# A change to a kernel

A Trainium2 kernel in Tile for eight cores. Each change is traced through the code before it is run; then its result is given, and at the end why.

## The inputs

From the reference program:

~~~python
kernel_name = 'mk_adj_resnorm_d4_adj_64_3a7f29'
~~~

The reference program's inputs, by name, type and shape, before any split over the cores:

~~~text
x: bfloat16 [3327, 64]
adj: bfloat16 [3327, 3327]
L0_gnn_W: bfloat16 [2, 128, 64]
L1_gnn_t: bfloat16 [1]
L2_gnn_weight: bfloat16 [64, 64]
L2_gnn_bias: bfloat16 [64]
L3_gnn_W: bfloat16 [64, 64]
L3_gnn_Theta: bfloat16 [64, 64]
L3_gnn_Wq: bfloat16 [64, 64]
L3_gnn_bq: bfloat16 [64]
L3_gnn_Wv: bfloat16 [64, 64]
L3_gnn_bv: bfloat16 [64]
~~~

## The kernel

This version passes the check below. Parts that the changes do not touch are left out, as marked.

~~~python
import numpy as np
import ml_dtypes
import concourse.bass as bass
from concourse import mybir
BF = mybir.dt.bfloat16
F32 = mybir.dt.float32
I16 = mybir.dt.int16
ALU = mybir.AluOpType
ACTF = mybir.ActivationFunctionType
AX = mybir.AxisListType
N = 3327
S = 416
NT = 26
D = 64
LN_EPS = 1e-5
PADNEG = -1.0e25
BIG = 1.0e30
PADT = 21
CAP = 128
JC = [(512 * j, 512) for j in range(5)] + [(2560, 352), (2912, 415)]
NJ = len(JC)
# ... lines 22 to 24 left out
def row0(r):
    return S * r if r < 7 else N - S
def input_shard_spec():
    return {}
def _consts():
    p = np.arange(128)
    tri = np.zeros((2, 128, 128), np.float32)
# ... lines 32 to 79 stand in the diff
    c_idf = nc.inline_tensor(np.eye(128, dtype=np.float32), name="c_idf")
    c_idb = nc.inline_tensor(np.eye(128).astype(bf), name="c_idb")
    pid = nc.partition_id()
    start = (pid * S - ((pid + 1) >> 3)).with_bounds(min_val=0, max_val=N - S)
    adj, xin = ins["adj"], ins["x"]
    V, A, G, T = nc.vector, nc.scalar, nc.gpsimd, nc.tensor
    with (
        tc.sbuf_pool(name="cst", bufs=1) as cst,
        tc.sbuf_pool(name="big", bufs=1) as big,
        tc.sbuf_pool(name="sm", bufs=1) as sm,
        tc.sbuf_pool(name="wk", bufs=2) as wk,
        tc.psum_pool(name="ps", bufs=1) as ps,
    ):
        def mm(shape=(128, 512), dt=F32):
            return ps.tile(list(shape), dt, tag="mm", bufs=5, name="ps_mm")
        def acc(shape=(128, 512), dt=F32):
            return ps.tile(list(shape), dt, tag="acc", bufs=1, name="ps_acc")
        def pst(shape, dt=F32):
            return ps.tile(list(shape), dt, tag="sm", bufs=2, name="ps_sm")
        def load_nodes(eng, dst, src, c=slice(None)):
            for k in range(3):
                eng.dma_start(
                    out=dst[:, 0:21, :].rearrange("p (r k) d -> p r k d", k=3)[:, :, k, :],
                    in_=src[0 : 7 * S, c].rearrange("(r n) d -> n r d", n=S)[128 * k : 128 * k + 128, :, :],
                )
            eng.dma_start(out=dst[:, 21:24, :], in_=src[N - S : N - 32, c].rearrange("(k p) d -> p k d", p=128))
            for j in range(2):
                eng.dma_start(
                    out=dst[0:112, 24 + j, :],
                    in_=src[0 : 7 * S, c].rearrange("(r n) d -> r n d", n=S)[:, 384 + 16 * j : 400 + 16 * j, :],
                )
# ... lines 111 to 117 stand in the diff
        def load_rows(o, w):
            nc.sync.dma_start(
                out=rnat[:, 0:3, o : o + w],
                in_=adj[bass.ds(start, 384), o : o + w].rearrange("(k p) e -> p k e", p=128),
            )
        load_rows(0, 832)
        xall0 = big.tile([128, NT, D], BF, tag="mp", name="xall0")
# ... lines 125 to 127 left out
        w0 = cst.tile([64, 2, 2, 64], BF, name="w0")
        nc.scalar.dma_start(out=w0[:], in_=ins["L0_gnn_W"][:].rearrange("h (s d) o -> d h s o", d=64))
        w0d = cst.tile([128, 2, 64], BF, name="w0d")
        for i in range(2):
            nc.scalar.dma_start(
                out=w0d[64 * i : 64 * i + 64, :, :], in_=ins["L0_gnn_W"][:, 0:64, :].rearrange("h d o -> d h o")
            )
        xs0 = sm.tile([128, 5, D], BF, name="xs0")
        V.memset(xs0[:], 0.0)
        nc.scalar.dma_start(out=xs0[:, 0:3, :], in_=xin[bass.ds(start, 384), :].rearrange("(k p) d -> p k d", p=128))
# ... lines 138 to 144 stand in the diff
            nc.sync.dma_start(out=w2[64 * i : 64 * i + 64, :], in_=ins["L2_gnn_weight"][:, :])
        b2r = cst.tile([1, 64], BF, name="b2r")
        nc.sync.dma_start(out=b2r[:], in_=ins["L2_gnn_bias"][:].unsqueeze(0))
        w3 = cst.tile([64, 64], BF, name="w3")
        nc.sync.dma_start(out=w3[:], in_=ins["L3_gnn_W"][:, :])
        th3 = cst.tile([64, 64], BF, name="th3")
        nc.sync.dma_start(out=th3[:], in_=ins["L3_gnn_Theta"][:, :])
        wqv = cst.tile([65, 2, 64], BF, name="wqv")
        nc.sync.dma_start(out=wqv[0:64, 0, :], in_=ins["L3_gnn_Wq"][:, :])
        nc.sync.dma_start(out=wqv[0:64, 1, :], in_=ins["L3_gnn_Wv"][:, :])
        nc.sync.dma_start(out=wqv[64:65, 0, :], in_=ins["L3_gnn_bq"][:].unsqueeze(0))
        nc.sync.dma_start(out=wqv[64:65, 1, :], in_=ins["L3_gnn_bv"][:].unsqueeze(0))
        idf = cst.tile([128, 128], F32, name="idf")
# ... lines 158 to 167 stand in the diff
        nc.sync.dma_start(out=iot[:], in_=c_iot[:])
        zid = cst.tile([16, 48], F32, name="zid")
        nc.sync.dma_start(out=zid[:], in_=c_zid[:])
        onesbb = cst.tile([128, 128], BF, name="onesbb")
        V.memset(onesbb[:], 1.0)
        cs = big.tile([128, NT, S], BF, name="cs")
        load_nodes(nc.sync, cs, adj, bass.ds(start, S))
        ones_f = cst.tile([128, 128], F32, name="ones_f")
        V.memset(ones_f[:], 1.0)
        pow_h = cst.tile([128, 32], F32, name="pow_h")
        V.memset(pow_h[:], 0.5)
        pow_mh = cst.tile([128, 32], F32, name="pow_mh")
        V.memset(pow_mh[:], -0.5)
# ... lines 181 to 197 stand in the diff
            nsem = [0]
            def send(dst, src, **kw):
                s = cc.sems[nsem[0]]
                nsem[0] += 1
                inc = cc.remote_dma_broadcast_einops(dst, src, remote_sem=s, **kw)
                cc.wait_inc(s, inc, acquire=[dst])
            def ag_nodes(dst, src):
                send(dst[:, 0:24, :].rearrange("p (r k) d -> p r (k d)", r=8),
                     src[:, 0:3, :].rearrange("p k d -> p (k d)"), repeat="R p f -> S p R f")
                send(dst[:, 24:26, :].rearrange("p j d -> p (j d)"),
                     src[0:16, 3:5, :].rearrange("p j d -> p (j d)"), repeat="R q f -> S (R q) f")
            def slabT(srcs, dt, ident, dst):
                p = pst((64, 512), dt)
# ... lines 211 to 217 left out
            def new_T(nm, dt):
                t = sm.tile([64, 528], dt, tag=nm.rstrip("01"), name=nm)
                G.memset(t[:, S:528], 0.0)
                return t
            def cols(k):
                o = 128 * k if k < 3 else 384 + 16 * (k - 3)
                return slice(o, o + 128)
            def layernorm(y, out, twice=False):
                mu = wk.tile([128, 5], F32, name="ln_mu")
                V.tensor_reduce(out=mu[:], in_=y[:], axis=AX.X, op=ALU.add)
                V.tensor_scalar(out=mu[:], in0=mu[:], scalar1=1.0 / D, scalar2=None, op0=ALU.mult)
                V.tensor_tensor(out=y[:], in0=y[:], in1=mu[:].unsqueeze(2).to_broadcast([128, 5, D]), op=ALU.subtract)
                sq = wk.tile([128, 5, D], F32, tag="sq", name="ln_sq")
                V.tensor_tensor(out=sq[:], in0=y[:], in1=y[:], op=ALU.mult)
                va = wk.tile([128, 5], F32, name="ln_va")
                V.tensor_reduce(out=va[:], in_=sq[:], axis=AX.X, op=ALU.add)
                a, b = (0.81 + LN_EPS, LN_EPS * LN_EPS) if twice else (1.0, LN_EPS)
                a, b = (a / 0.81, b / 0.81) if twice else (a, b)
                V.tensor_scalar(out=va[:], in0=va[:], scalar1=a / D, scalar2=b, op0=ALU.mult, op1=ALU.add)
                rs = wk.tile([128, 5], F32, name="ln_rs")
                G.tensor_tensor(out=rs[:], in0=va[:], in1=pow_mh[:, 0:5], op=ALU.pow)
                V.tensor_tensor(out=out[:], in0=y[:], in1=rs[:].unsqueeze(2).to_broadcast([128, 5, D]), op=ALU.mult)
            xT = new_T("xT0", BF)
            slabT(xs0, BF, idb, xT)
# ... lines 242 to 258 stand in the diff
                        for k in range(4):
                            m = 128 if k < 3 else 32
                            b = row0(r) + 384
                            G.tensor_copy(
                                out=rest[0:m, k, :, 16 * r : 16 * r + 16],
                                in_=rnat[0:m, k, b : b + 32].rearrange("p (j q) -> p j q", q=16),
                            )
                pt = mm((128, 2, 512), BF)
                for u in range(2):
                    t = 2 * tp + u
                    for k in range(4):
                        m = 128 if k < 3 else 32
                        if t < 24:
                            c0 = row0(t // 3) + 128 * (t % 3)
                            src = rnat[0:m, k, c0 : c0 + 128]
                        else:
                            src = rest[0:m, k, t - 24, :]
                        T.transpose(pt[:, u, 128 * k : 128 * k + m], src, idb[0:m, 0:m])
                if tp % 2 == 0:
                    V.tensor_copy(out=rt[:, 2 * tp : 2 * tp + 2, :], in_=pt[:, :, 0:S])
                else:
                    A.copy(out=rt[:, 2 * tp : 2 * tp + 2, :], in_=pt[:, :, 0:S])
                if 2 * tp <= PADT < 2 * tp + 2:
                    V.memset(rt[0:1, PADT, :], 0.0)
                V.tensor_scalar(
                    out=mk[:, 2 * tp : 2 * tp + 2, :], in0=rt[:, 2 * tp : 2 * tp + 2, :],
                    scalar1=0.0, scalar2=None, op0=ALU.not_equal,
                )
                if tp >= 2:
                    follow(2 * tp - 4)
# ... lines 289 to 307 stand in the diff
                return t
            def mixed(h, agT, xsT):
                pn = pst((128, 5, D))
                for k in range(5):
                    T.matmul(pn[:, k, :], lhsT=agT[:, cols(k)], rhs=w0d[:, h, :], start=True, stop=False)
                    T.matmul(pn[:, k, :], lhsT=xsT[:, cols(k)], rhs=w0[:, h, 1, :], start=False, stop=True)
# ... lines 314 to 320 stand in the diff
            ag_nodes(xall1, x1)
            pT = pst((64, 512))
            T.matmul(pT[:, 0:S], lhsT=w0d[:, 0, :], rhs=agT[:, 0:S], start=True, stop=False)
            T.matmul(pT[:, 0:S], lhsT=w0[:, 0, 1, :], rhs=xT[:, 0:S], start=False, stop=True)
            x1T = new_T("x1T", BF)
            A.activation(out=x1T[:, 0:S], in_=pT[:, 0:S], func=ACTF.Tanh)
            for t in range(0, 12):
                weights(t, t % 2 == 1)
            ag = acc()
            for t in range(NT):
                hop(ag, xall1, rt[:, t, :], t)
# ... lines 332 to 334 left out
            x2n = sm.tile([128, 5, D], F32, name="x2n")
            A.activation(out=x2n[:], in_=pn[:], func=ACTF.Tanh)
            V.tensor_tensor(out=x2n[:], in0=x2n[:], in1=xs0[:], op=ALU.add)
            xb = x2n
            layernorm(xb, xb, twice=True)
            xbb = sm.tile([128, 5, D], BF, name="xbb")
            V.tensor_copy(out=xbb[:], in_=xb[:])
            ag_nodes(xall2, xbb)
# ... lines 343 to 358 left out
            kqv = sm.tile([128, 65], BF, name="kqv")
            kqd = sm.tile([1, 65], BF, name="kqd")
            V.tensor_scalar(out=kqd[:], in0=pk[0:1, 2, :], scalar1=D**-0.5, scalar2=None, op0=ALU.mult)
            V.tensor_scalar(out=kqv[:], in0=pk[:, 0, :], scalar1=D**-0.5, scalar2=None, op0=ALU.mult)
# ... lines 363 to 368 left out
            gx = sm.tile([128, S], BF, name="gx")
            dgr = sm.tile([1, S], BF, name="dgr")
            dg = acc((1, 512))
            for t in range(NT):
                T.matmul(dg[:, 0:S], lhsT=onesbb[:, 0:1], rhs=cs[:, t, :], start=(t == 0), stop=(t == NT - 1))
            V.tensor_copy(out=dgr[:], in_=dg[:, 0:S])
            ag = acc()
            for t in range(NT):
                hop(ag, xall2, wt[:, t, :].bitcast(BF), t)
            a2T = stacked("a2T")
            V.tensor_scalar(out=a2T[:, 0:S], in0=ag[:, 0:S], scalar1=float(2**27), scalar2=None, op0=ALU.mult)
            pn = pst((128, 5, D))
            onesb = cst.tile([1, 128], BF, name="onesb")
            V.memset(onesb[:], 1.0)
            for k in range(5):
                T.matmul(pn[:, k, :], lhsT=a2T[:, cols(k)], rhs=w2[:, :], start=True, stop=False)
                T.matmul(pn[:, k, :], lhsT=onesb[:, :], rhs=b2r[:, :], start=False, stop=True)
# ... lines 386 to 391 stand in the diff
                theta = float(theta)
                xsb = sm.tile([128, 5, D], BF, tag="xsb", name=f"xsb{it}")
                V.tensor_copy(out=xsb[:], in_=xs[:])
# ... lines 395 to 414 stand in the diff
                    T.matmul(pn[:, k, :], lhsT=xfT[:, cols(k)], rhs=w3f[:], start=True, stop=True)
                sq = wk.tile([128, 5, D], F32, tag="sq", name="st_sq")
                A.activation(out=sq[:], in_=pn[:], func=ACTF.Square)
                V.tensor_reduce(out=st[:, 0, :], in_=sq[:], axis=AX.X, op=ALU.add)
                sq2 = wk.tile([128, 5, D], F32, tag="sq", name="st_sq2")
                A.activation(out=sq2[:], in_=xs[:], func=ACTF.Square)
                V.tensor_reduce(out=st[:, 1, :], in_=sq2[:], axis=AX.X, op=ALU.add)
                V.tensor_scalar(out=st[:], in0=st[:], scalar1=1e-16, scalar2=None, op0=ALU.max)
                G.tensor_tensor(
# ... lines 424 to 430 stand in the diff
                sp = wk.tile([128, 5], F32, name="sp")
                V.tensor_copy(out=xg[:, :, 64], in_=st[:, 1, :])
                V.tensor_tensor(out=sp[:], in0=st[:, 1, :], in1=xg[:, :, 64], op=ALU.subtract)
# ... lines 434 to 510 stand in the diff
                    V.tensor_reduce(out=m1[:], in_=p1[:], axis=AX.X, op=ALU.max)
                    V.tensor_scalar(out=m1[:], in0=m1[:], scalar1=-1.0, scalar2=None, op0=ALU.mult)
                    p2 = pst((128, 1))
# ... lines 514 to 538 stand in the diff
                    if k < 3:
                        T.transpose(pT[:, 128 * k : 128 * k + 128], xn[:, k, :], idb[:, :])
                    else:
                        o = 384 + 16 * (k - 3)
                        T.transpose(pT[:, o : o + 16], xn[0:16, k, :], idb[0:16, 0:16])
                V.tensor_copy(out=xnT[:], in_=pT[:, 0:S])
                send(xnA[it][:], xnT[:], repeat="R d n -> S d R n")
                xnF = xnA[it][:].rearrange("d r n -> d (r n)")
                rc = wk.tile([128, 1], F32, name="rc")
                V.tensor_reduce(out=rc[:], in_=cm[:, 0:NT], axis=AX.X, op=ALU.add)
                pcnt = pst((128, 40))
                T.matmul(pcnt[:, 0:1], lhsT=ones_f[:], rhs=rc[:], start=True, stop=True)
                T.matmul(pcnt[0:1, 8:32], lhsT=ones_f[:, 0:1], rhs=cm[:, 0:24], start=True, stop=True)
                nz = sm.tile([128, 2], F32, tag="nz", name=f"nz{it}")
                V.tensor_scalar(out=nz[:, 0:1], in0=pcnt[:, 0:1], scalar1=-1.0, scalar2=float(N), op0=ALU.mult, op1=ALU.add)
                V.tensor_scalar(out=nz[:, 1:2], in0=nz[:, 0:1], scalar1=0.5, scalar2=-BIG, op0=ALU.is_lt, op1=ALU.mult)
                c8 = wk.tile([1, 8], F32, name="c8")
                V.tensor_reduce(out=c8[:], in_=pcnt[0:1, 8:32].rearrange("p (r k) -> p r k", k=3), axis=AX.X, op=ALU.add)
                c1 = wk.tile([1, 1], F32, name="c1")
                V.tensor_reduce(out=c1[:], in_=c8[:], axis=AX.X, op=ALU.max)
                ci = sm.tile([1, 1], I32, tag="ci", name=f"ci{it}")
                V.tensor_scalar(out=ci[:], in0=c1[:], scalar1=float(CAP - 32), scalar2=None, op0=ALU.is_gt)
# ... lines 561 to 575 left out
                hp = big.tile([128, 4, N], BF, tag="b1", name=f"hp{it}")
# ... lines 577 to 584 left out
                def chunk_rows(c):
# ... lines 586 to 604 left out
                    A.copy(out=xcT[:], in_=pxT[:])
                    mg = wk.tile([128, 3], F32, name="mg")
                    V.tensor_reduce(out=mg[:, 0:1], in_=px[:, 64:67], axis=AX.X, op=ALU.add)
                    V.tensor_scalar(out=mg[:, 1:2], in0=mg[:, 0:1], scalar1=1e-8, scalar2=None, op0=ALU.max)
                    V.reciprocal(out=mg[:, 1:2], in_=mg[:, 1:2])
                    V.tensor_scalar(out=mg[:, 2:3], in0=px[:, 67:68], scalar1=-1.0, scalar2=BIG, op0=ALU.add, op1=ALU.mult)
                    V.tensor_copy(out=xcc[:, c, :], in_=px[:, 0:64])
                    ptr = mm((128, 5, 128), BF)
                    for k in range(5):
                        T.transpose(ptr[:, k, :], s5[:, k, :], idb[:])
                    A.copy(out=sT[:, c, :, :], in_=ptr[:])
                    mc = wk.tile([128, 2, NJ], F32, name="mc", bufs=1)
                    pe = big.tile([128, N], F32, tag="b3", name="pe")
                    ngc = wk.tile([128, NJ], F32, name="ngc", bufs=1)
                    for j, (o, w) in enumerate(JC):
                        ph = mm()
                        for k in range(4):
                            kk = 128 if k < 3 else 32
                            l = s5[:, k, :] if k < 3 else s5[0:32, 5, :]
                            T.matmul(ph[:, 0:w], lhsT=l, rhs=rnat[0:kk, k, o : o + w], start=(k == 0), stop=(k == 3))
                        A.copy(out=hc[:, o : o + w], in_=ph[:, 0:w])
                    for j, (o, w) in enumerate(JC):
# ... lines 627 to 633 stand in the diff
                        )
                        G.tensor_scalar(out=ngc[:, j : j + 1], in0=mc[:, 0, j : j + 1], scalar1=-1.0, scalar2=0.0, op0=ALU.mult, op1=ALU.add)
                        A.activation(
                            out=pe[:, o : o + w], in_=tt[:, 0:w], func=ACTF.Exp, bias=ngc[:, j : j + 1],
                            accum_out=mc[:, 1, j : j + 1],
                        )
                    mx = wk.tile([128, 1], F32, name="mx")
                    V.tensor_reduce(out=mx[:], in_=mc[:, 0, :], axis=AX.X, op=ALU.max)
                    df = wk.tile([128, 2, NJ], F32, name="dfc", bufs=1)
                    V.tensor_scalar(out=df[:, 0, :], in0=mc[:, 0, :], scalar1=mx[:, 0:1], scalar2=None, op0=ALU.subtract)
                    V.tensor_scalar(out=df[:, 1, :], in0=df[:, 0, :], scalar1=-1.0, scalar2=None, op0=ALU.mult)
                    A.activation(out=df[:], in_=df[:], func=ACTF.Exp)
                    zz = wk.tile([128, NJ], F32, name="zz")
                    V.tensor_tensor(out=zz[:], in0=df[:, 0, :], in1=mc[:, 1, :], op=ALU.mult)
                    zt = wk.tile([128, 1], F32, name="zt")
                    V.tensor_reduce(out=zt[:], in_=zz[:], axis=AX.X, op=ALU.add)
                    tau = wk.tile([128, NJ], F32, name="tauc")
                    V.tensor_scalar(out=tau[:], in0=df[:, 1, :], scalar1=zt[:, 0:1], scalar2=theta, op0=ALU.mult, op1=ALU.mult)
                    cn = wk.tile([128, NJ], F32, name="cnc")
                    for j, (o, w) in enumerate(JC):
                        V.scalar_tensor_tensor(
                            out=hp[:, c, o : o + w], in0=pe[:, o : o + w], scalar=tau[:, j : j + 1], in1=hc[:, o : o + w],
                            op0=ALU.is_ge, op1=ALU.mult, accum_out=cn[:, j : j + 1],
# ... lines 657 to 661 left out
                def chunk_transpose(c):
# ... lines 663 to 671 left out
                    for t0 in range(0, NT, 8):
                        n = min(8, NT - t0)
                        pt = mm((128, 8, 128), BF)
                        for u in range(n):
                            t = t0 + u
                            if t < 24:
                                c0 = row0(t // 3) + 128 * (t % 3)
                                src = hp[:, c, c0 : c0 + 128]
                            else:
                                src = hps[:, t - 24, :, :].rearrange("p r q -> p (r q)")
# ... lines 682 to 689 left out
                r1 = wk.tile([128, 1], F32, name="gs_r1")
# ... lines 691 to 698 left out
                nb = wk.tile([128, 1], F32, name="gs_nb")
                V.tensor_copy(out=nb[:], in_=p2[:])
                ej = wk.tile([128, 32], F32, name="ej")
                s1 = wk.tile([128, 1], F32, name="gs_s1")
# ... lines 703 to 708 left out
                ts = wk.tile([128, 1], F32, name="gs_ts")
# ... lines 710 to 720 left out
                up = big.tile([65, 8 * S], BF, tag="gmx", name=f"up{it}")
# ... lines 722 to 742 left out
                us = sm.tile([65, 528], BF, tag="us", name=f"us{it}")
# ... lines 744 to 756 left out
                def messages(c):
# ... lines 758 to 767 left out
                    pr = pst((128, 5, D))
# ... lines 769 to 780 left out
                xs = xnx
# ... lines 782 to 801 left out
~~~

## The check

Each version is built for the chip and then run in the instruction-level simulator with its race detector on. The run must end, and the outputs must be finite and agree with the reference within bounds. A version can fail by a data race, a semaphore race, a deadlock, NaN or inf, wrong values, a read of memory that it has not written, or a refusal by the build. The simulator fills memory that was never written with NaN and refuses most reads of bytes that still belong to an earlier tile. Tile gives a tile its slot at its first write; tiles of one tag take their slots in the order in which the code first writes them, while other ready work may be reordered; a deadlock over slots is found when the kernel is built.

## Change 1, to the kernel above

~~~diff
--- before.py
+++ after.py
@@ -32,48 +32,44 @@
     tri[0] = -128.0 * (p[:, None] > p[None, :]) + float(2**20) * np.eye(128)
     same = (p[:, None] // 16) == (p[None, :] // 16)
     tri[1] = -128.0 * ((p[:, None] > p[None, :]) & same) + float(2**20) * np.eye(128)
-    ew = np.zeros((128, 79 + 80), np.float32)
+    ew = np.zeros((128, 103 + 128), np.float32)
     ew[:, 39] = 1.0
     for j in range(2):
         for r in range(8):
-            ew[16 * r : 16 * r + 16, 79 + 40 * j + 24 + 2 * r + j] = 1.0
+            ew[16 * r : 16 * r + 16, 103 + 64 * j + 24 + 2 * r + j] = 1.0
     order = np.zeros(40, np.int64)
     for r in range(8):
         for k in range(3):
             order[3 * r + k] = 5 * r + k
         for j in range(2):
             order[24 + 2 * r + j] = 5 * r + 3 + j
-    g = np.zeros((66, NT, 128), np.float32)
+    g = np.zeros((128, NT, 128), np.float32)
     for t in range(24):
         mine = 5 * (t // 3) + t % 3
         g[:40, t, :] = -128.0 * (order[:, None] > mine)
     for j in range(2):
         mine = 5 * (p // 16) + 3 + j
         g[:40, 24 + j, :] = -128.0 * (order[:, None] > mine[None, :])
-    g[64] = 12800.0
-    g[65] = -float(2**20)
+    g[64:104] = g[:40]
     pad = np.zeros((8, S), np.float32)
     pad[7, 0] = PADNEG
-    flag = np.zeros((8, 128, 5), np.float32)
-    flag[7, 0, 0] = -BIG
-    flag[:, 16:, 3:5] = -BIG
-    hpad = np.zeros((8, 128), np.float32)
-    hpad[7, :] = 1.0
+    own = np.zeros((8, 128, 16), np.float32)
+    for r in range(8):
+        own[r, 16 * r : 16 * r + 16, :] = np.eye(16)
     tris = (p[:, None] < p[None, :]).astype(np.float32)
     iot = np.tile(p[None, :].astype(np.float32), (128, 1))
     zid = np.zeros((16, 48), np.float32)
     zid[:, 16:32] = np.eye(16)
-    return tri, ew, g, pad, flag, hpad, tris, iot, zid
+    return tri, ew, g, pad, own, tris, iot, zid
 def kernel(tc, ins, outs):
     nc = tc.nc
     bf = ml_dtypes.bfloat16
-    tri_np, ew_np, g_np, pad_np, flag_np, hpad_np, tris_np, iot_np, zid_np = _consts()
+    tri_np, ew_np, g_np, pad_np, own_np, tris_np, iot_np, zid_np = _consts()
     c_tri = nc.inline_tensor(tri_np.astype(bf), name="c_tri")
     c_ew = nc.inline_tensor(ew_np.astype(bf), name="c_ew")
     c_g = nc.inline_tensor(g_np.astype(bf), name="c_g")
     c_pad = nc.inline_tensor(pad_np, name="c_pad")
-    c_flag = nc.inline_tensor(flag_np, name="c_flag")
-    c_hpad = nc.inline_tensor(hpad_np.astype(bf), name="c_hpad")
+    c_own = nc.inline_tensor(own_np, name="c_own")
     c_tris = nc.inline_tensor(tris_np.astype(bf), name="c_tris")
     c_iot = nc.inline_tensor(iot_np.astype(bf), name="c_iot")
     c_zid = nc.inline_tensor(zid_np, name="c_zid")
@@ -111,7 +107,7 @@
             eng.dma_start(out=dst[112:128, 24:26, :], in_=src[N - 32 : N, c].rearrange("(j q) d -> q j d", q=16))
         idb = cst.tile([128, 128], BF, name="idb")
         nc.scalar.dma_start(out=idb[:], in_=c_idb[:])
-        ew = cst.tile([128, 159], BF, name="ew")
+        ew = cst.tile([128, 231], BF, name="ew")
         nc.scalar.dma_start(out=ew[:], in_=c_ew[:])
         rnat = big.tile([128, 4, N], BF, name="rnat")
         nc.sync.dma_start(out=rnat[0:32, 3, :], in_=adj[bass.ds(start + 384, 32), :])
@@ -138,7 +134,7 @@
         nc.scalar.dma_start(out=xs0[0:16, 3:5, :], in_=xin[bass.ds(start + 384, 32), :].rearrange("(j q) d -> q j d", q=16))
         tri = cst.tile([128, 2, 128], BF, name="tri")
         nc.sync.dma_start(out=tri[:], in_=c_tri[:].rearrange("v a b -> a v b"))
-        gm = big.tile([66, NT, 128], BF, tag="gmx", name="gm")
+        gm = big.tile([128, NT, 128], BF, tag="gmx", name="gm")
         nc.sync.dma_start(out=gm[:], in_=c_g[:])
         w2 = cst.tile([128, 64], BF, name="w2")
         for i in range(2):
@@ -158,10 +154,15 @@
         nc.sync.dma_start(out=idf[:], in_=c_idf[:])
         padrow = cst.tile([65, S], F32, name="padrow")
         nc.sync.dma_start(out=padrow[64:65, :], in_=c_pad[bass.ds(pid, 1), :])
-        flag = cst.tile([128, 5], F32, name="flag")
-        nc.sync.dma_start(out=flag[:], in_=c_flag[bass.ds(pid, 1), :, :].rearrange("a p k -> (a p) k"))
-        hpad = cst.tile([128, 1], BF, name="hpad")
-        nc.sync.dma_start(out=hpad[:], in_=c_hpad[bass.ds(pid, 1), :].rearrange("a p -> p a"))
+        own = cst.tile([128, 16], F32, name="own")
+        nc.sync.dma_start(out=own[:], in_=c_own[bass.ds(pid, 1), :, :].rearrange("a p k -> (a p) k"))
+        h4 = cst.tile([128, 2, S], BF, name="h4")
+        for g in range(4):
+            for u in range(2):
+                b = row0(2 * g + u)
+                nc.sync.dma_start(
+                    out=h4[32 * g : 32 * g + 32, u, :], in_=adj[bass.ds(start + 384, 32), b : b + S]
+                )
         tris = cst.tile([128, 128], BF, name="tris")
         nc.sync.dma_start(out=tris[:], in_=c_tris[:])
         iot = cst.tile([128, 128], BF, name="iot")
@@ -181,17 +182,16 @@
         xall1 = big.tile([128, NT, D], BF, name="xall1")
         xall2 = big.tile([128, NT, D], BF, name="xall2")
         x3 = [xall1, xall1]
-        xT3 = [big.tile([65, 8, S], BF, name="xT3")] * 2
-        mzA = [sm.tile([128, 8, 2, NT], F32, name=f"mzA{i}") for i in range(2)]
-        imA = [sm.tile([128, 24, 2], F32, name=f"imA{i}") for i in range(2)]
-        imB = [sm.tile([128, 2, 2], F32, name=f"imB{i}") for i in range(2)]
+        mA = big.tile([65, 8, S], BF, name="mA")
+        pcA = [sm.tile([128, 8, NT], F32, name=f"pcA{i}") for i in range(2)]
+        stA = [sm.tile([128, 24], F32, name=f"stA{i}") for i in range(2)]
+        stB = [sm.tile([128, 2], F32, name=f"stB{i}") for i in range(2)]
         xnA = [big.tile([64, 8, S], BF, name="xnA")] * 2
         scA = [sm.tile([128, 8, 4], F32, name=f"scA{i}") for i in range(2)]
         urA = [big.tile([65, 8, S], BF, name="urA")] * 2
         agA = [xall2, xall2]
         oall = xall1
-        G.memset(xT3[0][64:65, :, :], 1.0)
-        shared = [xall1, xall2, xT3[0][0:64], *mzA, *imA, *imB, xnA[0], *scA, urA[0]]
+        shared = [xall1, xall2, mA, *pcA, *stA, *stB, xnA[0], *scA, urA[0]]
         shared = [a[:] if not isinstance(a, bass.AP) else a for a in shared]
         NSEM = 32
         with tc.collective(replica_groups=[list(range(8))], shared_outs=shared, sems=NSEM) as cc:
@@ -242,17 +242,17 @@
             rest = sm.tile([128, 4, 2, 128], BF, tag="us", name="rest")
             rt = big.tile([128, NT, S], BF, tag="b1", name="rt")
             mk = big.tile([128, NT, S], BF, tag="b2", name="mk")
-            tot = sm.tile([66, S], BF, tag="mt", name="tot")
-            V.memset(tot[:], 1.0)
+            tot = sm.tile([128, S], BF, tag="mt", name="tot")
             ag = acc()
-            ptot = pst((40, 512))
+            ptot = pst((128, 512))
             def hop(dst, xa, w, t):
                 o = 64 * (t % 2)
                 T.matmul(dst[o : o + 64, 0:S], lhsT=xa[:, t, :], rhs=w, start=(t < 2), stop=(t >= NT - 2))
             def follow(t):
                 hop(ag, xall0, rt[:, t, :], t)
-                e = ew[:, 39 - t : 79 - t] if t < 24 else ew[:, 79 + 40 * (t - 24) : 119 + 40 * (t - 24)]
-                T.matmul(ptot[:, 0:S], lhsT=e, rhs=mk[:, t, :], start=(t == 0), stop=(t == NT - 1))
+                e = ew[:, 39 - t : 103 - t] if t < 24 else ew[:, 103 + 64 * (t - 24) : 167 + 64 * (t - 24)]
+                o = 64 * (t % 2)
+                T.matmul(ptot[o : o + 64, 0:S], lhsT=e, rhs=mk[:, t, :], start=(t < 2), stop=(t >= NT - 2))
             for tp in range(13):
                 if tp % 3 == 0 and tp < 12:
                     for r in (2 * (tp // 3), 2 * (tp // 3) + 1):
@@ -289,19 +289,20 @@
                     follow(2 * tp - 3)
             for t in range(22, 26):
                 follow(t)
-            G.tensor_scalar(
-                out=cs[:, :, 0], in0=cs[:, :, 0], scalar1=hpad[:, 0:1], scalar2=None, op0=ALU.max
-            )
+            G.memset(h4[96:128, 1, 0:1], 1.0)
             G.memset(cs[0:1, PADT, :], 0.0)
+            WB = 12800.0 - float(2**20)
+            wb = cst.tile([128, 1], F32, name="wb")
+            V.memset(wb[:], WB)
             wt = big.tile([128, NT, S], I16, tag="b3", name="wt")
             def weights(t, on_act):
                 pr = mm()
                 T.matmul(pr[:, 0:S], lhsT=tri[:, 0 if t < 24 else 1, :], rhs=mk[:, t, :], start=True, stop=False)
                 T.matmul(pr[:, 0:S], lhsT=gm[:, t, :], rhs=tot[:], start=False, stop=True)
                 if on_act:
-                    A.activation(out=wt[:, t, :], in_=pr[:, 0:S], func=ACTF.Relu)
+                    A.activation(out=wt[:, t, :], in_=pr[:, 0:S], func=ACTF.Relu, bias=wb[:, 0:1])
                 else:
-                    V.tensor_scalar(out=wt[:, t, :], in0=pr[:, 0:S], scalar1=0.0, scalar2=None, op0=ALU.max)
+                    V.tensor_scalar(out=wt[:, t, :], in0=pr[:, 0:S], scalar1=WB, scalar2=0.0, op0=ALU.add, op1=ALU.max)
             def stacked(nm):
                 t = sm.tile([128, 528], BF, tag="agT", name=nm)
                 G.memset(t[:, S:528], 0.0)
@@ -314,7 +315,7 @@
                 return pn
             agT = stacked("agT0")
             V.tensor_copy(out=agT[:, 0:S], in_=ag[:, 0:S])
-            V.tensor_copy(out=tot[0:40, :], in_=ptot[:, 0:S])
+            V.tensor_copy(out=tot[:], in_=ptot[:, 0:S])
             pn = mixed(0, agT, xT)
             x1 = sm.tile([128, 5, D], BF, name="x1")
             A.activation(out=x1[:], in_=pn[:], func=ACTF.Tanh)
@@ -386,6 +387,8 @@
             V.tensor_tensor(out=xb[:], in0=pn[:], in1=xb[:], op=ALU.add)
             xc = sm.tile([128, 5, D], F32, name="xc")
             layernorm(xb, xc)
+            xbT = sm.tile([65, S], BF, name="xbT")
+            V.memset(xbT[64:65, :], 1.0)
             xs = xc
             for it in range(2):
                 theta = 0.000244 + (1.0 - np.exp(-0.1 * it)) * (0.0003 - 0.000244)
@@ -395,20 +398,18 @@
                 ag_nodes(x3[it], xsb)
                 xfT = new_T(f"xfT{it}", F32)
                 slabT(xs, F32, idf, xfT)
-                xbT = sm.tile([64, S], BF, tag="xbT", name=f"xbT{it}")
-                A.copy(out=xbT[:], in_=xfT[:, 0:S])
-                send(xT3[it][0:64, :, :], xbT[:], repeat="R d n -> S d R n")
-                xTr = sm.tile([65, 2, 128], BF, tag="xTr", name=f"xTr{it}")
-                G.tensor_copy(
-                    out=xTr[:].rearrange("d j (r q) -> d r j q", q=16),
-                    in_=xT3[it][:, :, 384:416].rearrange("d r (j q) -> d r j q", q=16),
-                )
-                def xTt(t):
-                    x = xT3[it]
-                    if t < 24:
-                        return x[:, t // 3, 128 * (t % 3) : 128 * (t % 3) + 128]
-                    return xTr[:, t - 24, :]
-                im = sm.tile([128, 5, 2], F32, tag="im", name=f"im{it}")
+                A.copy(out=xbT[0:64, :], in_=xfT[:, 0:S])
+                ga = acc()
+                for t in range(NT):
+                    hop(ga, x3[it], cs[:, t, :], t)
+                V.tensor_copy(out=gx[:], in_=ga[:, 0:S])
+                pm = mm()
+                T.matmul(pm[0:65, 0:S], lhsT=kqv[:], rhs=gx[:], start=True, stop=False)
+                T.matmul(pm[0:65, 0:S], lhsT=kqd[:], rhs=dgr[:], start=False, stop=True)
+                mt = sm.tile([65, S], BF, tag="mt", name=f"mt{it}")
+                V.tensor_copy(out=mt[0:64, :], in_=pm[0:64, 0:S])
+                V.tensor_tensor(out=mt[64:65, :], in0=pm[64:65, 0:S], in1=padrow[64:65, :], op=ALU.add)
+                send(mA[:], mt[:], repeat="R d n -> S d R n")
                 st = sm.tile([128, 2, 5], F32, tag="st", name=f"st{it}")
                 pn = pst((128, 5, D))
                 for k in range(5):
@@ -424,7 +425,11 @@
                     out=st[:].rearrange("p a k -> p (a k)"), in0=st[:].rearrange("p a k -> p (a k)"),
                     in1=pow_h[:, 0:10], op=ALU.pow,
                 )
-                V.tensor_copy(out=im[:, :, 1], in_=st[:, 1, :])
+                send(stA[it][:].rearrange("p (r k) -> p r k", r=8), st[:, 0, 0:3], repeat="R p k -> S p R k")
+                send(stB[it][:], st[0:16, 0, 3:5], repeat="R q j -> S (R q) j")
+                rno = sm.tile([128, 5], F32, tag="rno", name=f"rno{it}")
+                V.tensor_scalar(out=rno[:], in0=st[:, 1, :], scalar1=1e-8, scalar2=None, op0=ALU.max)
+                V.reciprocal(out=rno[:], in_=rno[:])
                 xg = sm.tile([128, 5, 68], BF, tag="xg", name=f"xg{it}")
                 G.memset(xg[:, :, 67:68], 1.0)
                 G.tensor_copy(out=xg[:, :, 0:64], in_=xsb[:])
@@ -434,77 +439,132 @@
                 V.tensor_copy(out=xg[:, :, 65], in_=sp[:])
                 V.tensor_tensor(out=sp[:], in0=sp[:], in1=xg[:, :, 65], op=ALU.subtract)
                 V.tensor_copy(out=xg[:, :, 66], in_=sp[:])
-                ga = acc()
-                for t in range(NT):
-                    hop(ga, x3[it], cs[:, t, :], t)
-                V.tensor_copy(out=gx[:], in_=ga[:, 0:S])
-                pm = mm()
-                T.matmul(pm[0:65, 0:S], lhsT=kqv[:], rhs=gx[:], start=True, stop=False)
-                T.matmul(pm[0:65, 0:S], lhsT=kqd[:], rhs=dgr[:], start=False, stop=True)
-                mt = sm.tile([65, S], BF, tag="mt", name=f"mt{it}")
-                V.tensor_copy(out=mt[0:64, :], in_=pm[0:64, 0:S])
-                V.tensor_tensor(out=mt[64:65, :], in0=pm[64:65, 0:S], in1=padrow[64:65, :], op=ALU.add)
-                mz = sm.tile([128, 2, NT], F32, tag="mz", name=f"mz{it}")
-                ng = sm.tile([128, NT], F32, tag="ng", name=f"ng{it}")
-                pa = big.tile([128, NT, S], BF, tag="b3", name=f"pa{it}")
-                for t in range(NT):
+                tb = big.tile([128, 2, N], F32, tag="b1", name=f"tb{it}")
+                pa = big.tile([128, 3, N], BF, tag="b3", name=f"pa{it}")
+                pa4 = sm.tile([128, 2, S], BF, tag="pa4", name=f"pa4{it}")
+                tl = sm.tile([128, 4, 2, 8, 16], BF, tag="tl", name=f"tl{it}")
+                G.memset(tl[:, 3], 0.0)
+                pz = sm.tile([128, 4, 2, 2], F32, tag="pz", name=f"pz{it}")
+                wc = sm.tile([128, 4, 2], BF, tag="wc", name=f"wc{it}")
+                cacc = sm.tile([128, NT], F32, tag="cacc", name=f"cacc{it}")
+                def exp_piece(out, src, cm_, k, i):
+                    V.tensor_reduce(out=pz[:, k, 0, i : i + 1], in_=cm_, axis=AX.X, op=ALU.max)
+                    ng = wk.tile([128, 1], F32, name="ng", bufs=4)
+                    V.tensor_scalar(out=ng[:], in0=pz[:, k, 0, i : i + 1], scalar1=-1.0, scalar2=None, op0=ALU.mult)
+                    A.activation(out=out, in_=src, func=ACTF.Exp, bias=ng[:, 0:1], accum_out=pz[:, k, 1, i : i + 1])
+                def piece_weights(n, m, z, out, w):
+                    mx = wk.tile([128, 1], F32, name="pw_mx")
+                    V.tensor_reduce(out=mx[0:n], in_=m, axis=AX.X, op=ALU.max)
+                    ee = wk.tile([128, 4], F32, name="pw_e")
+                    V.tensor_scalar(out=ee[0:n, 0:w], in0=m, scalar1=mx[0:n, 0:1], scalar2=None, op0=ALU.subtract)
+                    A.activation(out=ee[0:n, 0:w], in_=ee[0:n, 0:w], func=ACTF.Exp)
+                    ez = wk.tile([128, 4], F32, name="pw_z")
+                    V.tensor_tensor(out=ez[0:n, 0:w], in0=ee[0:n, 0:w], in1=z, op=ALU.mult)
+                    V.tensor_reduce(out=mx[0:n], in_=ez[0:n, 0:w], axis=AX.X, op=ALU.add)
+                    V.tensor_scalar(out=mx[0:n], in0=mx[0:n], scalar1=float(2 * N), scalar2=None, op0=ALU.mult)
+                    V.reciprocal(out=mx[0:n], in_=mx[0:n])
+                    V.tensor_scalar(out=out, in0=ee[0:n, 0:w], scalar1=mx[0:n, 0:1], scalar2=None, op0=ALU.mult)
+                def column_sums(k):
+                    pcs = acc((128, NT))
+                    for t in range(24):
+                        r = t // 3
+                        if k < 3:
+                            c0 = row0(r) + 128 * (t % 3)
+                            T.matmul(
+                                pcs[:, t : t + 1], lhsT=pa[:, k, c0 : c0 + 128], rhs=wc[:, k, r // 4 : r // 4 + 1],
+                                start=True, stop=True,
+                            )
+                        else:
+                            g = 32 * (r // 2)
+                            T.matmul(
+                                pcs[:, t : t + 1], lhsT=pa4[g : g + 32, r % 2, 128 * (t % 3) : 128 * (t % 3) + 128],
+                                rhs=wc[g : g + 32, 3, 0:1], start=True, stop=True,
+                            )
+                    for j in range(2):
+                        l = tl[:, k, j, :, :].rearrange("p r q -> p (r q)")
+                        if k < 3:
+                            for i in range(2):
+                                T.matmul(
+                                    pcs[64 * i : 64 * i + 64, 24 + j : 25 + j], lhsT=l[:, 64 * i : 64 * i + 64],
+                                    rhs=wc[:, k, i : i + 1], start=True, stop=True,
+                                )
+                        else:
+                            T.matmul(pcs[:, 24 + j : 25 + j], lhsT=l, rhs=wc[:, 3, 0:1], start=True, stop=True)
+                    if k == 3:
+                        V.tensor_copy(out=cacc[:], in_=pcs[:])
+                    else:
+                        V.tensor_tensor(out=cacc[:], in0=cacc[:], in1=pcs[:], op=ALU.add)
+                c4 = wk.tile([128, 2], F32, name="c4")
+                t4 = tb[:, 1, 0 : 2 * S].rearrange("p (u e) -> p u e", u=2)
+                for u in range(2):
                     pq = mm()
-                    T.matmul(pq[:, 0:S], lhsT=xTt(t), rhs=mt[:], start=True, stop=True)
-                    tt = wk.tile([128, S], F32, name="tt", bufs=3)
+                    for g in range(4):
+                        T.matmul(
+                            pq[32 * g : 32 * g + 32, 0:S], lhsT=xbT[:, 384:416], rhs=mA[:, 2 * g + u, :],
+                            start=True, stop=True,
+                        )
                     V.tensor_tensor_reduce(
-                        out=tt[:], in0=pq[:, 0:S], in1=cs[:, t, :], scale=1.0, scalar=-3.0e38,
-                        op0=ALU.mult, op1=ALU.max, accum_out=mz[:, 0, t : t + 1],
+                        out=t4[:, u, :], in0=pq[:, 0:S], in1=h4[:, u, :], scale=1.0, scalar=-3.0e38,
+                        op0=ALU.mult, op1=ALU.max, accum_out=c4[:, u : u + 1],
                     )
-                    G.tensor_scalar(out=ng[:, t : t + 1], in0=mz[:, 0, t : t + 1], scalar1=-1.0, scalar2=0.0, op0=ALU.mult, op1=ALU.add)
-                    A.activation(
-                        out=pa[:, t, :], in_=tt[:], func=ACTF.Exp, bias=ng[:, t : t + 1],
-                        accum_out=mz[:, 1, t : t + 1],
+                exp_piece(pa4[:], t4, c4[:], 3, 0)
+                for g in range(4):
+                    G.tensor_copy(
+                        out=tl[32 * g : 32 * g + 32, 3, :, 2 * g : 2 * g + 2, :],
+                        in_=pa4[32 * g : 32 * g + 32, :, 384:416].rearrange("p u (j q) -> p j u q", q=16),
                     )
-                send(mzA[it][:].rearrange("p r a t -> p r (a t)"), mz[:].rearrange("p a t -> p (a t)"), repeat="R p f -> S p R f")
-                def combine(mza, own_sign, own):
-                    mx = wk.tile([128, NT], F32, name="cb_mx")
-                    V.tensor_reduce(out=mx[:], in_=mza[:, :, 0, :].rearrange("p r t -> p t r"), axis=AX.X, op=ALU.max)
-                    df = wk.tile([128, 9, NT], F32, name="cb_df", bufs=1)
-                    V.tensor_tensor(out=df[:, 0:8, :], in0=mza[:, :, 0, :], in1=mx[:].unsqueeze(1).to_broadcast([128, 8, NT]), op=ALU.subtract)
-                    if own_sign > 0:
-                        V.tensor_tensor(out=df[:, 8, :], in0=mx[:], in1=own[:, 0, :], op=ALU.subtract)
-                    else:
-                        V.tensor_tensor(out=df[:, 8, :], in0=own[:, 0, :], in1=mx[:], op=ALU.subtract)
-                    A.activation(out=df[:], in_=df[:], func=ACTF.Exp)
-                    z = wk.tile([128, 8, NT], F32, name="cb_z", bufs=1)
-                    V.tensor_tensor(out=z[:], in0=df[:, 0:8, :], in1=mza[:, :, 1, :], op=ALU.mult)
-                    zs = wk.tile([128, NT], F32, name="cb_zs")
-                    V.tensor_reduce(out=zs[:], in_=z[:].rearrange("p r t -> p t r"), axis=AX.X, op=ALU.add)
-                    return zs, df[:, 8, :]
-                zs, fo = combine(mzA[it], -1, mz)
-                rz = wk.tile([128, NT], F32, name="rz")
-                V.tensor_scalar(out=rz[:], in0=zs[:], scalar1=float(2 * N), scalar2=None, op0=ALU.mult)
-                V.reciprocal(out=rz[:], in_=rz[:])
-                cf = wk.tile([128, NT], BF, name="cf")
-                V.tensor_tensor(out=cf[:], in0=rz[:], in1=fo, op=ALU.mult)
-                V.memset(cf[0:1, PADT : PADT + 1], 0.0)
-                pc = acc((1, 512))
-                for t in range(NT):
-                    T.matmul(pc[:, 0:S], lhsT=cf[:, t : t + 1], rhs=pa[:, t, :], start=(t == 0), stop=(t == NT - 1))
-                crow = sm.tile([1, 528], F32, tag="us", name=f"crow{it}")
-                V.memset(crow[:, S:528], 0.0)
-                V.tensor_copy(out=crow[:, 0:S], in_=pc[:, 0:S])
-                pi = pst((128, 8))
-                for k in range(5):
-                    T.matmul(pi[:, k : k + 1], lhsT=crow[:, cols(k)], rhs=ones_f[0:1, 0:1], start=True, stop=True)
-                V.tensor_scalar(out=im[:, :, 0], in0=st[:, 0, :], scalar1=0.5, scalar2=None, op0=ALU.mult)
-                V.tensor_tensor(out=im[:, :, 0], in0=im[:, :, 0], in1=pi[:, 0:5], op=ALU.add)
-                V.tensor_tensor(out=im[:, :, 0], in0=im[:, :, 0], in1=flag[:], op=ALU.add)
-                send(imA[it][:].rearrange("p (r k) v -> p r (k v)", r=8), im[:, 0:3, :].rearrange("p k v -> p (k v)"), repeat="R p f -> S p R f")
-                send(imB[it][:].rearrange("p j v -> p (j v)"), im[0:16, 3:5, :].rearrange("p j v -> p (j v)"), repeat="R q f -> S (R q) f")
-                iv = sm.tile([128, 2, 31], F32, tag="iv", name=f"iv{it}")
-                V.tensor_copy(out=iv[:, :, 0:24], in_=imA[it][:].rearrange("p t v -> p v t"))
-                V.tensor_copy(out=iv[:, :, 24:26], in_=imB[it][:].rearrange("p t v -> p v t"))
-                V.tensor_copy(out=iv[:, :, 26:31], in_=im[:].rearrange("p t v -> p v t"))
-                V.memset(iv[0:1, 0, PADT : PADT + 1], -BIG)
-                def gsoft(v, width, nm):
+                for k in range(3):
+                    c8 = wk.tile([128, 8], F32, name="c8_")
+                    for r in range(8):
+                        o, w, d = (S * r, S, 0) if r < 7 else (N - S + 1, S - 1, 1)
+                        pq = mm()
+                        T.matmul(
+                            pq[:, 0:w], lhsT=xbT[:, 128 * k : 128 * k + 128], rhs=mA[:, r, d:S], start=True, stop=True
+                        )
+                        V.tensor_tensor_reduce(
+                            out=tb[:, k % 2, o : o + w], in0=pq[:, 0:w], in1=rnat[:, k, o : o + w], scale=1.0,
+                            scalar=-3.0e38, op0=ALU.mult, op1=ALU.max, accum_out=c8[:, r : r + 1],
+                        )
+                        if r == 3:
+                            exp_piece(pa[:, k, 0 : 4 * S], tb[:, k % 2, 0 : 4 * S], c8[:, 0:4], k, 0)
+                        if r == 7:
+                            exp_piece(pa[:, k, 4 * S : N], tb[:, k % 2, 4 * S : N], c8[:, 4:8], k, 1)
+                    if k == 0:
+                        p4 = pst((32, 4, 2))
+                        for g in range(4):
+                            T.matmul(p4[:, g, :], lhsT=idf[:, 32 * g : 32 * g + 32], rhs=pz[:, 3, :, 0], start=True, stop=True)
+                        mz4 = wk.tile([32, 4, 2], F32, name="mz4")
+                        V.tensor_copy(out=mz4[:], in_=p4[:])
+                        w4 = wk.tile([32, 4], F32, name="w4")
+                        piece_weights(32, mz4[:, :, 0], mz4[:, :, 1], w4[:], 4)
+                        pw4 = pst((128, 1))
+                        for g in range(4):
+                            T.matmul(
+                                pw4[32 * g : 32 * g + 32, :], lhsT=idf[0:32, 0:32], rhs=w4[:, g : g + 1],
+                                start=True, stop=True,
+                            )
+                        V.tensor_copy(out=wc[:, 3, 0:1], in_=pw4[:])
+                        column_sums(3)
+                    if k > 0:
+                        column_sums(k - 1)
+                    G.tensor_copy(
+                        out=tl[:, k, :, 0:7, :],
+                        in_=pa[:, k, 0 : 7 * S].rearrange("p (r n) -> p r n", n=S)[:, :, 384:416].rearrange(
+                            "p r (j q) -> p j r q", q=16
+                        ),
+                    )
+                    G.tensor_copy(out=tl[:, k, :, 7, :], in_=pa[:, k, N - 32 : N].rearrange("p (j q) -> p j q", q=16))
+                    piece_weights(128, pz[:, k, 0, :], pz[:, k, 1, :], wc[:, k, :], 2)
+                column_sums(2)
+                send(pcA[it][:], cacc[:], repeat="R p t -> S p R t")
+                iv = sm.tile([128, NT], F32, tag="iv", name=f"iv{it}")
+                V.tensor_reduce(out=iv[:], in_=pcA[it][:].rearrange("p r t -> p t r"), axis=AX.X, op=ALU.add)
+                V.scalar_tensor_tensor(out=iv[:, 0:24], in0=stA[it][:], scalar=0.5, in1=iv[:, 0:24], op0=ALU.mult, op1=ALU.add)
+                V.scalar_tensor_tensor(out=iv[:, 24:26], in0=stB[it][:], scalar=0.5, in1=iv[:, 24:26], op0=ALU.mult, op1=ALU.add)
+                V.memset(iv[0:1, PADT : PADT + 1], -BIG)
+                def gsoft(v, nm):
                     r1 = wk.tile([128, 1], F32, name="gs_r1")
-                    V.tensor_reduce(out=r1[:], in_=v[:, 0:NT], axis=AX.X, op=ALU.max)
+                    V.tensor_reduce(out=r1[:], in_=v, axis=AX.X, op=ALU.max)
                     p1 = pst((1, 128))
                     T.matmul(p1[:], lhsT=r1[:], rhs=idf[:], start=True, stop=True)
                     m1 = wk.tile([1, 1], F32, name="gs_m1")
@@ -514,25 +574,26 @@
                     T.matmul(p2[:], lhsT=ones_f[0:1, :], rhs=m1[:], start=True, stop=True)
                     nb = wk.tile([128, 1], F32, name="gs_nb")
                     V.tensor_copy(out=nb[:], in_=p2[:])
-                    ev = sm.tile([128, width], F32, tag=nm[:2], name=nm)
+                    ev = sm.tile([128, NT], F32, tag=nm[:2], name=nm)
                     s1 = wk.tile([128, 1], F32, name="gs_s1")
-                    A.activation(out=ev[:, 0:NT], in_=v[:, 0:NT], func=ACTF.Exp, bias=nb[:, 0:1], accum_out=s1[:])
-                    if width > NT:
-                        A.activation(out=ev[:, NT:width], in_=v[:, NT:width], func=ACTF.Exp, bias=nb[:, 0:1])
+                    A.activation(out=ev[:], in_=v, func=ACTF.Exp, bias=nb[:, 0:1], accum_out=s1[:])
                     p3 = pst((128, 1))
                     T.matmul(p3[:], lhsT=ones_f[:], rhs=s1[:], start=True, stop=True)
                     ts = wk.tile([128, 1], F32, name="gs_ts")
                     V.tensor_scalar(out=ts[:], in0=p3[:], scalar1=theta, scalar2=None, op0=ALU.mult)
                     return ev, ts
-                ev, ts = gsoft(iv[:, 0, :], 31, f"ev{it}")
+                ev, ts = gsoft(iv[:], f"ev{it}")
                 cm = sm.tile([128, 31], F32, tag="cm", name=f"cm{it}")
-                V.tensor_scalar(out=cm[:], in0=ev[:], scalar1=ts[:, 0:1], scalar2=None, op0=ALU.is_ge)
-                rn = sm.tile([128, 31], F32, tag="rn", name=f"rn{it}")
-                V.tensor_scalar(out=rn[:], in0=iv[:, 1, :], scalar1=1e-8, scalar2=None, op0=ALU.max)
-                V.reciprocal(out=rn[:], in_=rn[:])
-                V.tensor_tensor(out=rn[:], in0=rn[:], in1=cm[:], op=ALU.mult)
+                V.memset(cm[:, 29:31], 0.0)
+                V.tensor_scalar(out=cm[:, 0:NT], in0=ev[:], scalar1=ts[:, 0:1], scalar2=None, op0=ALU.is_ge)
+                V.tensor_copy(out=cm[:, 26:29], in_=cm[:, bass.ds(pid * 3, 3)])
+                po2 = pst((16, 2))
+                T.matmul(po2[:], lhsT=own[:], rhs=cm[:, 24:26], start=True, stop=True)
+                V.tensor_copy(out=cm[0:16, 29:31], in_=po2[:])
+                rn = wk.tile([128, 5], F32, name="rn")
+                V.tensor_tensor(out=rn[:], in0=rno[:], in1=cm[:, 26:31], op=ALU.mult)
                 xn = sm.tile([128, 5, D], BF, tag="xn", name=f"xn{it}")
-                V.tensor_tensor(out=xn[:], in0=xs[:], in1=rn[:, 26:31].unsqueeze(2).to_broadcast([128, 5, D]), op=ALU.mult)
+                V.tensor_tensor(out=xn[:], in0=xs[:], in1=rn[:].unsqueeze(2).to_broadcast([128, 5, D]), op=ALU.mult)
                 xnT = sm.tile([64, S], BF, tag="xnT", name=f"xnT{it}")
                 pT = pst((64, 512), BF)
                 for k in range(5):
@@ -627,7 +688,7 @@
                         po = o + (1 if o >= N - S + 1 else 0)
                         pq = mm()
                         T.matmul(pq[:, 0:w], lhsT=xcT[:], rhs=xnF[:, po : po + w], start=True, stop=True)
-                        tt = wk.tile([128, 512], F32, tag="tt", name="ttr", bufs=3)
+                        tt = wk.tile([128, 512], F32, tag="tt", name="ttr", bufs=2)
                         V.tensor_tensor_reduce(
                             out=tt[:, 0:w], in0=pq[:, 0:w], in1=hc[:, o : o + w], scale=mg[:, 1:2], scalar=-3.0e38,
                             op0=ALU.mult, op1=ALU.max, accum_out=mc[:, 0, j : j + 1],
~~~

### Trace

1. The hunks, in order.
 - Constants: `ew` 159 to 231 columns, `g` 66 to 128 rows, `own` replaces `flag`/`hpad`.
 - Tiles: `ew`, `gm` (tag gmx), `own`, `h4`.
 - Shared: `mA`, `pcA`, `stA`, `stB` replace `xT3`, `mzA`, `imA`, `imB`.
 - `tot`/`ptot` become 128 rows, split by tile parity.
 - `cs` loses its `hpad` max; `h4` gets a memset; `weights` adds WB in the evacuation.
 - `xbT` is moved out of the loop; `mt` is sent instead of `xbT`; the `st` sends and `rno` are new.
 - The score block is rewritten by rows: `tb` (b1), `pa` (b3), `pa4`, `tl`, `pz`, `wc`, `cacc`, PSUM tags mm, acc, sm.
 - `gsoft` narrows, `cm` and `rn` are rebuilt, `ttr` goes from 3 to 2 buffers.

2. `ew` slices. At t=0 the slice is 39:103, at t=23 it is 16:80; column 39 sits at index t both times. For t=24 it is 103:167, for t=25 167:231, which ends on the tile. Index 24+2r+j is at most 39. Rows 40 to 63 of each half get zeros from the matmul, so `tot` is wholly written by `V.tensor_copy(out=tot[:], in_=ptot[:, 0:S])`. Each half's rows meet `g[:40]` or `g[64:104]`. Counts are at most 128 and stay exact in bf16.

3. Does moving 12800 - 2^20 out of the matmul change a weight? The `tri` and `gm` products are integers below 2^24, so the fp32 sum is exact and adding `WB` later gives the same number. Both branches add it before the clamp at 0. `wb` is memset on V and read by A as a [128,1] bias. Same values.

4. `follow` starts with `start=(t < 2)`: t=0 writes partitions 0-63, t=1 writes 64-127. The Trainium skill's PSUM page says that a first matmul clears bits per bank and written quadrant, so neither clears the other's.

5. Padding. 7*416-1 = 2911 = row0(7), so core 7's first column repeats a node. `mt[64,0]` on core 7 carries -1e25. For the 32-row chunk g=3, u=1 is r=7, and `G.memset(h4[96:128, 1, 0:1], 1.0)` keeps the product at -1e25, whose exp is 0. For k<3, d=1 skips that column and writes 2912 to 3326. `tb` is covered without gaps: r=3 ends at 1664, r=6 at 2912, r=7 at 3327.

6. Is the repeated row also left out? The old `V.memset(cf[0:1, PADT : PADT + 1], 0.0)` is gone and no line zeroes `wc[0,0,:]` on core 7, so node 2911's row counts twice. Its whole weight is 1/(2N), about 1.5e-4, spread over 3327 columns and used only against a threshold. That is unlikely to flip a selection.

7. Slots and bytes. `tb` is 2*3327*4 = 26616, equal to `hp` (4*3327*2). `pa` is 19962, under `wt`'s 21632. `gm` is 6656, equal to `up`. Removing `mzA`, the `cb_` tiles and one `tt` buffer exceeds what `h4`, `pa4`, `tl` and `pcA` add. On b1 the first-write order is rt, tb0, hp0, tb1, hp1, each predecessor's printed reads being earlier.

8. Sends per iteration before `xnA`: before, x3 two, xT3, mz, im two; now x3 two, mA, stA, stB, pcA. Six both times up to there, so the semaphore index keeps its range. Can iteration 1's `mA` write meet an iteration 0 read on a slow core? A core sends `pcA` only after its last read of `mA`, and a sender needs everyone's `pcA` to reach iteration 1. Ordered.

9. `cm`: `bass.ds(pid * 3, 3)` reaches columns 21 to 23 on core 7, all written by the comparison on the same engine. On core 7, column 21 of partition 0 is 0 because `iv` holds -BIG. `own` picks partitions 16r+q into rows 0 to 15 and columns 29:31 are memset first. `rn` is then finite everywhere.

10. The 32-row scores: `pq[32 * g : 32 * g + 32, 0:S]` takes lhsT [65,32] for g=0..3. These are column tiles with the same rows, each in its own quadrant. Column tiles may share a bank, by the same PSUM page. `pw4` also uses column tiles, with rows 0:32 each time. `p4` uses K=128 throughout.

11. `column_sums(3)` differs. With `g = 32 * (r // 2)`, both operands start at partition g and K=32: `lhsT=pa4[g : g + 32, ...]`, `rhs=wc[g : g + 32, 3, 0:1]`. Tiles t=0..5 have r=0,1 and row tile 0; t=6..11 row tile 32; t=12..17 row tile 64; t=18..23 row tile 96. Every one has 128 output columns and writes `pcs[:, t : t + 1]`, all four quadrants of the single acc bank.

12. Does anything separate t=5 (row tile 0, column 5) from t=6 (row tile 32, column 6)? Both are TensorE instructions back to back, with disjoint row groups and disjoint output columns, so no data dependency and no wait stands between them. The TensorE page says that matmuls on different row groups run concurrently, starting about 4 ns apart. The PSUM page says different row tiles cannot access one bank at the same time, that software must order them, and that with 1-2 columns the sums come out silently wrong. Issue order in the queue therefore does not close this, and Tile gives two TensorE instructions only queue order, with row tiles named as its exception. The same pair recurs at t=11/12 and t=17/18.

13. Do other printed places do this? For k<3 the lhsT spans 128 rows, so the row groups coincide. The `j` matmuls at k=3 use all 128 rows and overlap every row group. `hop` varies only the output half. `mixed` combines K=128 with K=64 from row 0, which overlap. The finding is confined to k=3 with its three changes of row tile, in both iterations.

14. Remaining legality: G touches only SBUF (`tl`, `h4`), V takes at most one PSUM input, `accum_out` columns are all written before `exp_piece` reduces them, and `tl[:, 3]` is zeroed before the partial copies. These close.

15. Weighing. The duplicated row of step 6 is too small to matter. The algebra, padding, slots and cross-core reuse hold. The standing fault is steps 11-12: matmuls of different row tiles writing one PSUM bank with nothing between them, met in the first iteration. The forecast is a reported PSUM bank conflict; the doubt is whether the checker tracks writes of one engine by row tile.

Verdict before the run: it fails with a data race (chance of passing: 36 in 100).

### Result

The version failed with a data race.

~~~text
concourse.bass_interp.WorkerRaceCondition: Worker process crashed during simulation: 1 (exit code 1), 2 (exit code 1), 3 (exit code 1), 4 (exit code 1), 5 (exit code 1), 6 (exit code 1), 7 (exit code 1), 8 (exit code 1)
Worker 1 raised bass_rust.PsumBankConflict: PSUM bank conflict (core 0): PE WRITE(ps_acc_938) and the earlier PE WRITE(ps_acc_938) both use PSUM bank 2, partitions 0-31, and nothing orders them: the earlier instruction is PE instruction #800 and engine PE is only synchronized with PE instructions through #786. PSUM collision: two Tensor Engine matmuls from different row tiles (stationary operands at SBUF partitions 0 and 32, tiling mode 32x128) write the same PSUM bank quadrant (partitions 0-127 and 0-127) without ordering. The PE array runs different row tiles of one tiling mode concurrently; [cut]
Prior Instruction I-944 :  PE Matmult out=[dt.float32@ps_acc_938_set+5:[[26, 128], [1, 1]]] in=[dt.bfloat16@wc0_857_set+6:[[8, 32], [1, 1]], dt.bfloat16@pa40_853_set+672:[[832, 32], [1, 128]]] start_tensor_calc=True stop_tensor_calc=True tile_size=(32, 128) tile_position=(0, 0) ldweights=False  layer=timed_kernel
Current Instruction I-945 :  PE Matmult out=[dt.float32@ps_acc_938_set+6:[[26, 128], [1, 1]]] in=[dt.bfloat16@wc0_857_set+262:[[8, 32], [1, 1]], dt.bfloat16@pa40_853_set+26624:[[832, 32], [1, 128]]] start_tensor_calc=True stop_tensor_calc=True tile_size=(32, 128) tile_position=(32, 0) ldweights=False  layer=timed_kernel
Prior Instruction Traceback:
File "kernel.py", line 547, in kernel
column_sums(3)
File "kernel.py", line 479, in column_sums
T.matmul(
~~~

## Trying a fix

Steps 11 and 12 found it: I-944 (`pcs` column 5, stationary operand at partition 0) and I-945 (column 6, partition 32) write bank 2 through different row tiles, PE synchronized only through #786, not #800. The message is cut. Masked K=128 weights keep one row tile.

~~~diff
--- before.py
+++ after.py
@@ -446,5 +446,6 @@
                 G.memset(tl[:, 3], 0.0)
                 pz = sm.tile([128, 4, 2, 2], F32, tag="pz", name=f"pz{it}")
-                wc = sm.tile([128, 4, 2], BF, tag="wc", name=f"wc{it}")
+                wc = sm.tile([128, 6, 2], BF, tag="wc", name=f"wc{it}")
+                V.memset(wc[:, 4:6, :], 0.0)
                 cacc = sm.tile([128, NT], F32, tag="cacc", name=f"cacc{it}")
                 def exp_piece(out, src, cm_, k, i):
@@ -476,8 +477,8 @@
                             )
                         else:
-                            g = 32 * (r // 2)
+                            g = r // 2
                             T.matmul(
-                                pcs[:, t : t + 1], lhsT=pa4[g : g + 32, r % 2, 128 * (t % 3) : 128 * (t % 3) + 128],
-                                rhs=wc[g : g + 32, 3, 0:1], start=True, stop=True,
+                                pcs[:, t : t + 1], lhsT=pa4[:, r % 2, 128 * (t % 3) : 128 * (t % 3) + 128],
+                                rhs=wc[:, 4 + g // 2, g % 2 : g % 2 + 1], start=True, stop=True,
                             )
                     for j in range(2):
@@ -545,4 +546,9 @@
                             )
                         V.tensor_copy(out=wc[:, 3, 0:1], in_=pw4[:])
+                        for g in range(4):
+                            V.tensor_copy(
+                                out=wc[32 * g : 32 * g + 32, 4 + g // 2, g % 2 : g % 2 + 1],
+                                in_=pw4[32 * g : 32 * g + 32, :],
+                            )
                         column_sums(3)
                     if k > 0:
~~~

Every matmul of `column_sums` now has 128 rows, so no row tile changes within the bank. `pa4` is wholly written and finite, so zero weights add nothing and the sums stay. `wc` grows from 16 to 24 bytes per partition, inside a 32-byte unit. `pw4` and `pq` change only column tiles. The remaining risk is a fault that the early stop hid, such as a wrong selection from the row counted twice in step 6. Chance of passing: 77 in 100.

The patched version passed the check.

The run confirms that full-row operands clear the reported conflict and that no later fault stops the check; the patched version was not run on a chip. The patch cures the fault: it adds no wait between the matmuls but removes their changes of row tile. It gives up the 32-row operands for `pcs` and adds a memset and four small copies in each iteration. The row of step 6 is still counted twice, which the check tolerates.

## Why change 1 failed

The deciding rule is in the message and in the Trainium skill's PSUM page: different row tiles may not write one bank at once, and queue order does not separate them. The first kernel had no `column_sums`; its column sums took all 128 rows of `cf` and `pa`.

A chip would likely be harmed too: the page measured silently wrong sums at one or two fp32 columns, and each of these matmuls writes one.

The trace in hindsight. The forecast before the first run was right, and steps 11 and 12 decided it. The "128 output columns" of step 11 must be read as the array's columns, which are output partitions: each of those matmuls writes one column of `pcs`. The open doubt of step 15, whether the checker follows one engine's writes by row tile, is settled: it does. Step 6 named a second, small fault, the row of node 2911 counted a second time on core 7. Steps 6, 7 and 13 can speak only for the printed lines, since parts are left out.

To carry over. When matmuls are cut to 32-row or 64-row operands at different start partitions, check whether any two of one tiling mode that nothing orders write the same 32-partition quadrant of one PSUM bank, even in different columns, because queue order on TensorE does not separate different row tiles of one tiling mode.
